# A change to a kernel

A Trainium2 kernel in Tile for eight cores. Each change is traced through the code before it is run; then its result is given, and at the end why.

## The inputs

From the reference program:

~~~python
kernel_name = 'mk_adj_ffn_d1_adj_r2_f63699'
~~~

The reference program's inputs, by name, type and shape, before any split over the cores:

~~~text
x: bfloat16 [16, 512, 128]
adj: bfloat16 [16, 512, 512]
L0_gnn_Wq: bfloat16 [128, 128]
L0_gnn_Wk: bfloat16 [128, 128]
L0_gnn_Wv: bfloat16 [128, 128]
L0_gnn_Wo: bfloat16 [128, 128]
L0_gnn_bo: bfloat16 [128]
L0_ffn_router_w: bfloat16 [8, 128]
L0_ffn_w1: bfloat16 [8, 341, 128]
L0_ffn_w2: bfloat16 [8, 128, 341]
L0_ffn_w3: bfloat16 [8, 341, 128]
~~~

## The kernel

This version passes the check below.

~~~python
from concourse import mybir
from concourse.libnrt import PhysicalAddress, get_dma_mask_from_physical, logical_to_physical_core_id
from concourse.masks import make_identity
BF = mybir.dt.bfloat16
F32 = mybir.dt.float32
U32 = mybir.dt.uint32
ALU = mybir.AluOpType
ACT = mybir.ActivationFunctionType
AX = mybir.AxisListType
SH = ("core_a", "core_b", "hbm")
GROUPS = [list(range(8))]
H = 341
KT = [(0, 128), (128, 128), (256, 85)]
W3O = 352
W2O = 704
SIG = 2.0**-59
LSIG = 40.8956838
WC = 1088
def input_shard_spec():
    return {
        "x": (SH, None, None),
        "adj": (SH, None, None),
        "L0_ffn_w1": (SH, None, None),
        "L0_ffn_w2": (SH, None, None),
        "L0_ffn_w3": (SH, None, None),
    }
def kernel(tc, ins, outs):
    nc = tc.nc
    x, adj, out = ins["x"], ins["adj"], outs[0]
    V, S, G, PE, SP = nc.vector, nc.scalar, nc.gpsimd, nc.tensor, nc.sync
    ET = mybir.EngineType
    with (
        tc.sbuf_pool(name="const", bufs=1) as cp,
        tc.sbuf_pool(name="work", bufs=3) as wp,
        tc.psum_pool(name="acc", bufs=2) as pa,
        tc.manual_schedule(engines={ET.PE, ET.Activation, ET.DVE, ET.Pool}),
    ):
        x_sb = cp.tile([128, 2, 4, 128], BF, name="x_sb")
        wn = cp.tile([128, 4, 128], BF, name="wn")
        rw = cp.tile([8, 128], BF, name="rw")
        bo_b = cp.tile([128, 128], BF, name="bo_b")
        adj_sb = cp.tile([128, 2, 4, 512], BF, name="adj_sb")
        w13 = cp.tile([128, 2, 3, 128], BF, name="w13")
        w2n = cp.tile([128, H], BF, name="w2n")
        warm = cp.tile([128, 1], F32, name="warm")
        ident = cp.tile([128, 128], BF, name="ident")
        identf = cp.tile([128, 128], F32, name="identf")
        mhalf = cp.tile([128, 4], F32, name="mhalf")
        eps6 = cp.tile([128, 1], F32, name="eps6")
        epsl = cp.tile([128, 1], F32, name="epsl")
        sel4 = cp.tile([128, 4], BF, name="sel4")
        krow = cp.tile([128, 1], F32, name="krow")
        iota8i = cp.tile([128, 8], mybir.dt.int32, name="iota8i")
        iota8 = cp.tile([128, 8], F32, name="iota8")
        wqT = cp.tile([128, 2, 4, 32], BF, name="wqT")
        wkT = cp.tile([128, 2, 4, 32], BF, name="wkT")
        wvT = cp.tile([128, 128], BF, name="wvT")
        wo_pad = cp.tile([128, 2, 4, 32], BF, name="wo_pad")
        woT = cp.tile([128, 2, 128], BF, name="woT")
        rwT = cp.tile([128, 8], F32, name="rwT")
        wown = cp.tile([128, WC], BF, name="wown")
        wall = cp.tile([128, 8, WC], BF, name="wall")
        qT = cp.tile([128, 2, 2, 512], BF, name="qT")
        kT = cp.tile([128, 2, 2, 512], BF, name="kT")
        vp = cp.tile([128, 2, 4, 8, 32], BF, name="vp")
        adjT = cp.tile([128, 2, 4, 512], BF, name="adjT")
        nmT = cp.tile([128, 2, 512], BF, name="nmT")
        x2 = cp.tile([128, 2, 4, 128], F32, name="x2")
        xb = cp.tile([128, 2, 4, 128], F32, name="xb")
        xn2T = cp.tile([128, 2, 512], BF, name="xn2T")
        gd = nc.dram_tensor("gd", [2, 8, 4, 128], BF)
        gb = cp.tile([128, 2, 2560], BF, name="gb")
        gm = cp.tile([128, 2, 2, 512], BF, name="gm")
        wpk = cp.tile([128, 2, 3, 256], BF, name="wpk")
        w2pk = cp.tile([128, 3, 2, 128], BF, name="w2pk")
        sel = cp.tile([32, 2, 4, 128], BF, name="sel")
        gates = cp.tile([128, 2, 8, 4], BF, name="gates")
        ys = cp.tile([128, 2, 512], BF, name="ys")
        every = cp.tile([128, 2, 8, 512], BF, name="every")
        V.memset(warm[:], 0.0)
        S.dma_start(out=wn[:, 0], in_=ins["L0_gnn_Wq"][:, :])
        SP.dma_start(out=x_sb[:, 0], in_=x[0].rearrange("(p t) c -> p t c", t=4))
        SP.dma_start(out=wn[:, 1], in_=ins["L0_gnn_Wk"][:, :])
        SP.dma_start(out=adj_sb[:, 0], in_=adj[0].rearrange("(p t) k -> p t k", t=4))
        S.activation(warm[:], warm[:], ACT.Exp)
        SP.dma_start(out=wn[:, 2], in_=ins["L0_gnn_Wv"][:, :])
        SP.dma_start(out=x_sb[:, 1], in_=x[1].rearrange("(p t) c -> p t c", t=4))
        SP.dma_start(out=adj_sb[:, 1], in_=adj[1].rearrange("(p t) k -> p t k", t=4))
        for i, n in enumerate(["w1", "w3"]):
            w = ins["L0_ffn_" + n]
            SP.dma_start(out=w13[:, i, 0:2], in_=w[0, 0:256].rearrange("(k p) c -> p k c", p=128))
            SP.dma_start(out=w13[0:85, i, 2], in_=w[0, 256:341])
        SP.dma_start(out=w2n[:], in_=ins["L0_ffn_w2"][0])
        SP.dma_start(out=wn[:, 3], in_=ins["L0_gnn_Wo"][:, :])
        SP.dma_start(out=rw[:], in_=ins["L0_ffn_router_w"][:, :])
        SP.dma_start(
            out=bo_b[:], in_=ins["L0_gnn_bo"][:].rearrange("(o c) -> o c", o=1).to_broadcast([128, 128])
        )
        make_identity(nc, ident[:])
        G.memset(mhalf[:], -0.5)
        G.memset(eps6[:], 1e-6)
        G.memset(epsl[:], 1e-6 * SIG)
        V.memset(wqT[:], 0.0)
        V.memset(wkT[:], 0.0)
        V.memset(vp[:, 0], 0.0)
        V.memset(vp[:, 0, :, :, 16:17], 1.0)
        i32 = ident[:].rearrange("p (h j) -> p h j", j=32)[:, :, 16]
        V.tensor_copy(identf[:], ident[:])
        V.tensor_copy(sel4[:], i32)
        V.tensor_reduce(krow[:], i32, AX.X, ALU.add)
        G.memset(every[:, 0].bitcast(F32), 0.0)
        def late_consts():
            G.memset(every[:, 1].bitcast(F32), 0.0)
            G.memset(vp[:, 1], 0.0)
            G.memset(vp[:, 1, :, :, 16:17], 1.0)
            G.memset(wo_pad[:], 0.0)
            G.memset(wown[:, 341:352], 0.0)
            G.memset(wown[:, 693:704], 0.0)
            G.memset(wown[:, W2O + 256 : W2O + 384], 0.0)
            for hf in range(2):
                for t in range(4):
                    G.tensor_copy(
                        sel[:, hf, t].rearrange("k (e r) -> k e r", r=32),
                        ident[0:32, hf * 16 : hf * 16 + 16]
                        .rearrange("k (e t o) -> k e t o", t=4, o=1)[:, :, t]
                        .to_broadcast([32, 4, 32]),
                    )
            G.iota(iota8i[:], pattern=[[1, 8]], base=0, channel_multiplier=0)
            G.tensor_copy(iota8[:], iota8i[:])
        pools = {}
        nm_ = [0]
        def psb(dt=F32, name="m"):
            n = 512 if dt == F32 else 1024
            nm_[0] += 1
            if "pro" in pools and nm_[0] % 2 == 0:
                return pools["s"].tile([128, n], dt, name=name, tag="s")
            if "m" in pools:
                return pools["m"].tile([128, n], dt, name=name, tag="m")
            return pa.tile([128, n], dt, name=name, tag="acc")
        def prep_qkv():
            pw = psb(BF, "pw")
            for i in range(2):
                PE.transpose(pw[:, i * 128 : i * 128 + 128], wn[:, i], ident[:])
            S.activation(
                wqT[:, :, :, 0:16], pw[:, 0:128].rearrange("p (g h d) -> p g h d", g=2, d=16), ACT.Copy, scale=0.25
            )
            S.copy(wkT[:, :, :, 0:16], pw[:, 128:256].rearrange("p (g h d) -> p g h d", g=2, d=16))
        def prep_v():
            pw = psb(BF, "pwv")
            PE.transpose(pw[:, 0:128], wn[:, 2], ident[:])
            S.copy(wvT[:], pw[:, 0:128])
        def prep_w13():
            pw2 = psb(BF, "pw2")
            for i in range(2):
                for k, (o, n) in enumerate(KT):
                    PE.transpose(pw2[:, i * 352 + o : i * 352 + o + n], w13[0:n, i, k], ident[0:n, 0:n])
            V.tensor_copy(
                wown[:, 0:704].rearrange("p (a n) -> p a n", a=2)[:, :, 0:341],
                pw2[:, 0:704].rearrange("p (a n) -> p a n", a=2)[:, :, 0:341],
            )
        def prep_w2():
            pw3 = psb(BF, "pw3")
            for k, (o, n) in enumerate(KT):
                PE.transpose(pw3[0:n, k * 128 : k * 128 + 128], w2n[:, o : o + n], ident[:])
            V.tensor_copy(wown[:, W2O : W2O + 256], pw3[:, 0:256])
            V.tensor_copy(wown[0:85, W2O + 256 : W2O + 384], pw3[0:85, 256:384])
        def prep_wo0():
            V.tensor_copy(wo_pad[:, :, :, 0:16], wn[:, 3].rearrange("p (g h d) -> p g h d", g=2, d=16))
        def prep_wo():
            pw4 = psb(BF, "pw4")
            for g in range(2):
                PE.transpose(
                    pw4[:, g * 128 : g * 128 + 128], wo_pad[:, g].rearrange("p h d -> p (h d)"), ident[:]
                )
            PE.transpose(pw4[:, 256:264], rw[:], ident[0:8, 0:8])
            V.tensor_copy(woT[:], pw4[:, 0:256].rearrange("p (g c) -> p g c", g=2))
            V.tensor_copy(rwT[:], pw4[:, 256:264])
        def ln_stats(src, tag):
            st = wp.tile([128, 4, 6], F32, name="st" + tag, tag="st")
            mv = wp.tile([128, 4, 2], F32, name="mv" + tag, tag="mv")
            rs = wp.tile([128, 4], F32, name="rs" + tag, tag="rs")
            for t in range(4):
                V.bn_stats(st[:, t], src[:, t])
            for t in range(4):
                V.bn_aggr(mv[:, t], st[:, t])
            return mv, rs
        def ln_rstd(mv, rs):
            G.tensor_tensor(rs[:], rs[:], mhalf[:], ALU.pow)
        def ln_apply(src, xn, mv, rs):
            for t in range(4):
                V.tensor_scalar(xn[:, t], src[:, t], mv[:, t, 0:1], rs[:, t : t + 1], ALU.subtract, ALU.mult)
        xnT = {}
        def ln1(b):
            xnT[b] = wp.tile([128, 512], BF, name="xnT", tag="xnT", bufs=2)
            xn = wp.tile([128, 4, 128], BF, name="xn", tag="xn", bufs=2)
            mv, rs = ln_stats(x_sb[:, b], "a%d" % b)
            V.tensor_scalar(rs[:], mv[:, :, 1], 1e-5, None, ALU.add)
            return xn, mv, rs
        def ln1b(b, a):
            xn, mv, rs = a
            ln_apply(x_sb[:, b], xn, mv, rs)
        def ln1c(b, a):
            xn = a[0]
            pt = psb(BF, "pt")
            for t in range(4):
                PE.transpose(pt[:, t * 128 : t * 128 + 128], xn[:, t], ident[:])
            V.tensor_copy(xnT[b][:], pt[:, 0:512])
        pqk = {}
        def qk_mm(b, g):
            pk = psb(F32, "pk")
            pq = psb(F32, "pq")
            PE.matmul(pk[:], wkT[:, g].rearrange("p h d -> p (h d)"), xnT[b][:], start=True, stop=True)
            PE.matmul(pq[:], wqT[:, g].rearrange("p h d -> p (h d)"), xnT[b][:], start=True, stop=True)
            pqk[b, g] = pq, pk
        def q_ev(b, g):
            if b == 0 and g == 0:
                S.copy(qT[:, g, b], pqk[b, g][0][:])
            elif b == 0:
                V.tensor_copy(qT[:, g, b], pqk[b, g][0][:])
            else:
                V.tensor_tensor(qT[:, g, b], pqk[b, g][0][:], nmT[:, g], ALU.add)
        def k_ev(b, g):
            if b == 1 or g == 1:
                S.activation(kT[:, g, b], pqk[b, g][1][:], ACT.Identity, bias=krow[:])
            else:
                V.tensor_scalar(kT[:, g, b], pqk[b, g][1][:], krow[:], None, ALU.add)
        def vproj(b):
            p = psb(F32, "pv")
            for t in range(4):
                PE.matmul(
                    p[:, t * 128 : t * 128 + 128], xnT[b][:, t * 128 : t * 128 + 128], wvT[:], start=(t == 0), stop=(t == 3)
                )
            pv_ = p[:, 0:512].rearrange("p (t h d) -> p t h d", t=4, d=16)
            if b:
                S.copy(vp[:, b, :, :, 0:16], pv_)
            else:
                V.tensor_copy(vp[:, b, :, :, 0:16], pv_)
        def adj_prep(b, half, eng):
            p = psb(BF, "padj")
            for kk in range(2):
                kt = half * 2 + kk
                for qt in range(4):
                    PE.transpose(
                        p[:, (kk * 4 + qt) * 128 : (kk * 4 + qt) * 128 + 128],
                        adj_sb[:, b, qt].rearrange("p (k t) -> p t k", t=4)[:, kt],
                        ident[:],
                    )
            d = adjT[:, b, half * 2 : half * 2 + 2].rearrange("p a q -> p (a q)")
            if eng is S:
                S.activation(d, p[:, 0:1024], ACT.Identity, bias=epsl[:], scale=SIG)
            else:
                V.tensor_scalar(d, p[:, 0:1024], 1e-6, SIG, ALU.add, ALU.mult)
        gr = {}
        def gram():
            pg = gr[0] = psb(F32, "pgram")
            for i, w in enumerate((wqT, wkT)):
                for g in range(2):
                    m = w[:, g].rearrange("p h d -> p (h d)")
                    PE.matmul(
                        pg[:, (i * 2 + g) * 128 : (i * 2 + g) * 128 + 128], m, m, start=(i + g == 0), stop=(i + g == 2)
                    )
        def score_flag():
            pg = gr[0]
            rr = cp.tile([128, 2, 2], F32, name="rr")
            rm = gr[1] = cp.tile([128, 2], BF, name="rm")
            for h in range(4):
                V.tensor_reduce(
                    rr[h * 32 : h * 32 + 32].rearrange("p a b -> p (a b)"),
                    pg[h * 32 : h * 32 + 32, 0:512].rearrange("p (a n) -> p a n", a=4)[:, :, h * 32 : h * 32 + 32],
                    AX.X,
                    ALU.add,
                    apply_absolute_value=True,
                )
            V.tensor_tensor(rm[:], rr[:, :, 0], rr[:, :, 1], ALU.max)
        def score_flag2():
            pg, rm = psb(F32, "pgmax"), gr[1]
            for i in range(2):
                PE.matmul(
                    pg[0:1, i * 128 : 128 + i * 128], rm[:, i : i + 1], ident[:], start=(i == 0), stop=(i == 1)
                )
            r2 = cp.tile([1, 2], F32, name="r2")
            fl = cp.tile([1, 1], mybir.dt.int32, name="fl")
            V.tensor_reduce(r2[:], pg[0:1, 0:256].rearrange("p (a n) -> p a n", a=2), AX.X, ALU.max)
            V.tensor_scalar(fl[:], r2[:, 0:1], r2[:, 1:2], 0.0605, ALU.mult, ALU.is_gt)
            return fl
        def true_max():
            for b in range(2):
                if b == 0:
                    q_, k_ = qT[:, :, 0], kT[:, :, 0]
                else:
                    mv, rs = ln_stats(x_sb[:, 1], "f")
                    V.tensor_scalar(rs[:], mv[:, :, 1], 1e-5, None, ALU.add)
                    S.activation(rs[:], rs[:], ACT.Sqrt)
                    V.reciprocal(rs[:], rs[:])
                    xn = wp.tile([128, 4, 128], BF, name="xnm", tag="xn", bufs=2)
                    ln_apply(x_sb[:, 1], xn, mv, rs)
                    pt = psb(BF, "ptm")
                    for t in range(4):
                        PE.transpose(pt[:, t * 128 : t * 128 + 128], xn[:, t], ident[:])
                    xm = wp.tile([128, 512], BF, name="xm", tag="xm", bufs=1)
                    V.tensor_copy(xm[:], pt[:, 0:512])
                    qkm = wp.tile([128, 4, 512], BF, name="qkm", tag="pr", bufs=5)
                    for g in range(2):
                        for i, w in enumerate((wqT, wkT)):
                            p = psb(F32, "pqkm")
                            PE.matmul(p[:], w[:, g].rearrange("p h d -> p (h d)"), xm[:], start=True, stop=True)
                            V.tensor_copy(qkm[:, i * 2 + g], p[:])
                    q_, k_ = qkm[:, 0:2], qkm[:, 2:4]
                nmn = wp.tile([128, 4, 2, 4, 32], BF, name="nmn", tag="nmn", bufs=1)
                V.memset(nmn[:], 0.0)
                for t in range(4):
                    la = wp.tile([128, 512], F32, name="la", tag="la", bufs=1)
                    S.activation(la[:], adj_sb[:, b, t], ACT.Ln, bias=eps6[:])
                    mx = wp.tile([128, 8], F32, name="mx", tag="mx", bufs=2)
                    for g in range(2):
                        for h in range(4):
                            p = psb(F32, "psm")
                            PE.matmul(
                                p[:, 0:512],
                                q_[h * 32 : h * 32 + 32, g, t * 128 : t * 128 + 128],
                                k_[h * 32 : h * 32 + 32, g],
                                start=True,
                                stop=True,
                            )
                            sm = wp.tile([128, 512], F32, name="sm", tag="sm", bufs=1)
                            V.tensor_tensor(
                                sm[:].rearrange("q (t p) -> q t p", t=4),
                                p[:, 0:512].rearrange("q (t p) -> q t p", t=4),
                                la[:].rearrange("q (p t) -> q t p", t=4),
                                ALU.add,
                            )
                            V.tensor_reduce(mx[:, g * 4 + h : g * 4 + h + 1], sm[:], AX.X, ALU.max)
                    V.tensor_scalar(
                        nmn[:, t, :, :, 16], mx[:].rearrange("p (g h) -> p g h", g=2), -1.0, LSIG, ALU.mult, ALU.add
                    )
                for g in range(2):
                    p = psb(BF, "pnm")
                    for t in range(4):
                        PE.transpose(
                            p[:, t * 128 : t * 128 + 128], nmn[:, t, g].rearrange("p h j -> p (h j)"), ident[:]
                        )
                    if b == 0:
                        V.tensor_tensor(qT[:, g, 0], qT[:, g, 0], p[:, 0:512], ALU.add)
                    else:
                        V.tensor_copy(nmT[:, g], p[:, 0:512])
            S.activation(warm[:], warm[:], ACT.Exp)
        oT = {}
        po = {}
        sp_ = {}
        ex_ = {}
        pr_ = {}
        UN = [(b, g, kt, hp) for b in range(2) for g in range(2) for kt in range(4) for hp in range(2)]
        def smat(i):
            if i >= 32:
                return
            b, g, kt, hp = UN[i]
            p = pools["s"].tile([128, 1024], F32, name="ps", tag="s")
            for hh in range(2):
                h = hp * 2 + hh
                PE.matmul(
                    p[:, hh * 512 : hh * 512 + 512],
                    kT[h * 32 : h * 32 + 32, g, b, kt * 128 : kt * 128 + 128],
                    qT[h * 32 : h * 32 + 32, g, b],
                    start=True,
                    stop=True,
                )
            sp_[i] = p
        def expu(i):
            b, g, kt, hp = UN[i]
            if hp == 0:
                pr_[i // 2] = wp.tile([128, 4, 512], BF, name="pr", tag="pr", bufs=5)
            ex = ex_[i] = wp.tile([128, 2, 512], BF, name="ex", tag="ex", bufs=8)
            S.activation(ex[:].rearrange("p a q -> p (a q)"), sp_.pop(i)[:], ACT.Exp)
        def mulu(i):
            b, g, kt, hp = UN[i]
            ex = ex_.pop(i)
            E = G if i in POOLU else V
            E.tensor_tensor(
                pr_[i // 2][:, hp * 2 : hp * 2 + 2],
                ex[:],
                adjT[:, b, kt : kt + 1].to_broadcast([128, 2, 512]),
                ALU.mult,
            )
        def pv(j):
            if j < 0:
                return
            b, g, kt, _ = UN[2 * j]
            if kt == 0:
                po[b, g] = pa.tile([128, 512], F32, name="po", tag="acc")
            pr = pr_.pop(j)
            for h in range(4):
                PE.matmul(
                    po[b, g][h * 32 : h * 32 + 32, :],
                    vp[:, b, kt, g * 4 + h],
                    pr[:, h],
                    start=(kt == 0),
                    stop=(kt == 3),
                )
        nrm = {}
        def norm_a(b, g, eng):
            ob = wp.tile([128, 512], BF, name="ob", tag="ob")
            if eng is S:
                S.copy(ob[:], po[b, g][:])
            else:
                V.tensor_copy(ob[:], po[b, g][:])
            nrm[b, g] = ob
        def norm_b(b, g):
            ob = nrm[b, g]
            pd = psb(F32, "pd")
            for t in range(4):
                PE.matmul(
                    pd[:, t * 4 : t * 4 + 4], ob[:, t * 128 : t * 128 + 128], sel4[:], start=(t == 0), stop=(t == 3)
                )
            rf = wp.tile([128, 16], F32, name="rf", tag="rf")
            rd = wp.tile([128, 16, 32], BF, name="rd", tag="rd")
            V.reciprocal(rf[:], pd[:, 0:16])
            rfb = rf[:].rearrange("p (a o) -> p a o", o=1).to_broadcast([128, 16, 32])
            if b:
                S.copy(rd[:], rfb)
            else:
                V.tensor_copy(rd[:], rfb)
            nrm[b, g] = ob, rd
        def norm_c(b, g):
            ob, rd = nrm[b, g]
            pd = psb(F32, "pd2")
            for t in range(4):
                PE.matmul(
                    pd[:, t * 128 : t * 128 + 128],
                    rd[:, t * 4 : t * 4 + 4].rearrange("p h j -> p (h j)"),
                    ident[:],
                    start=(t == 0),
                    stop=(t == 3),
                )
            o = wp.tile([128, 512], BF, name="o", tag="o", bufs=4)
            V.tensor_tensor(o[:], ob[:], pd[:], ALU.mult)
            oT[b, g] = o
        pst = {}
        def post_xb(b):
            G.tensor_tensor(
                xb[:, b], x_sb[:, b], bo_b[:].rearrange("p (o c) -> p o c", o=1).to_broadcast([128, 4, 128]), ALU.add
            )
        def post_a(b):
            p = psb(F32, "pwo")
            n = 0
            for t in range(4):
                for g in range(2):
                    PE.matmul(
                        p[:, t * 128 : t * 128 + 128],
                        oT[b, g][:, t * 128 : t * 128 + 128],
                        woT[:, g],
                        start=(n == 0),
                        stop=(n == 7),
                    )
                    n += 1
            V.tensor_tensor(x2[:, b], xb[:, b], p[:, 0:512].rearrange("p (t c) -> p t c", t=4), ALU.add)
        def post_a2(b):
            mv, rs = ln_stats(x2[:, b], "b%d" % b)
            V.tensor_scalar(rs[:], mv[:, :, 1], 1e-5, None, ALU.add)
            pst[b] = (mv, rs)
        def post_a3(b):
            ln_rstd(*pst[b])
        def post_b(b):
            xnf = wp.tile([128, 4, 128], F32, name="xnf", tag="xnf", bufs=2)
            mv, rs = pst[b]
            if b:
                nb = wp.tile([128, 4], F32, name="nb", tag="nb")
                V.scalar_tensor_tensor(nb[:], mv[:, :, 0], -1.0, rs[:], ALU.mult, ALU.mult)
                for t in range(4):
                    S.activation(xnf[:, t], x2[:, b, t], ACT.Identity, bias=nb[:, t : t + 1], scale=rs[:, t : t + 1])
            else:
                ln_apply(x2[:, b], xnf, mv, rs)
            pst[b] = xnf
        def post_b2(b):
            xnf = pst[b]
            pt = psb(F32, "pt2")
            for t in range(4):
                PE.transpose(pt[:, t * 128 : t * 128 + 128], xnf[:, t], identf[:])
            xfT = wp.tile([128, 512], F32, name="xfT", tag="xfT", bufs=2)
            S.copy(xfT[:], pt[:])
            G.tensor_copy(xn2T[:, b], xfT[:])
            pst[b] = xfT
        def post_c(b):
            xfT = pst[b]
            pl = psb(F32, "pl")
            for t in range(4):
                PE.matmul(
                    pl[:, t * 8 : t * 8 + 8], xfT[:, t * 128 : t * 128 + 128], rwT[:], start=(t == 0), stop=(t == 3)
                )
            T = lambda n: wp.tile([128, 4, 8], F32, name=n, tag=n, bufs=2)
            lg, tv, tf, ee, et, er, m1, m2 = [T(n) for n in ("lg", "tv", "tf", "ee", "et", "er", "m1", "m2")]
            ti = wp.tile([128, 4, 8], U32, name="ti", tag="ti", bufs=2)
            V.tensor_copy(lg[:].rearrange("p t e -> p (t e)"), pl[:, 0:32])
            pst[b] = (lg, tv, tf, ee, et, er, m1, m2, ti)
        def post_c2(b):
            lg, tv, tf, ee, et, er, m1, m2, ti = pst[b]
            for t in range(4):
                V.max(tv[:, t], lg[:, t])
            V.tensor_tensor(ee[:], lg[:], tv[:, :, 0:1].to_broadcast([128, 4, 8]), ALU.subtract)
        def post_cx(b):
            lg, tv, tf, ee, et, er, m1, m2, ti = pst[b]
            if b == 0:
                S.activation(ee[:], ee[:], ACT.Exp)
            else:
                S.activation(et[:], ee[:], ACT.Tanh, scale=0.5)
        def post_c3(b):
            lg, tv, tf, ee, et, er, m1, m2, ti = pst[b]
            for t in range(4):
                V.max_index(ti[:, t], tv[:, t], lg[:, t])
            E = V
            E.tensor_copy(tf[:], ti[:])
        def post_c4(b):
            lg, tv, tf, ee, et, er, m1, m2, ti = pst[b]
            i8 = iota8[:].rearrange("p (o e) -> p o e", o=1).to_broadcast([128, 4, 8])
            V.tensor_tensor(m1[:], i8, tf[:, :, 0:1].to_broadcast([128, 4, 8]), ALU.is_equal)
            V.tensor_tensor(m2[:], i8, tf[:, :, 1:2].to_broadcast([128, 4, 8]), ALU.is_equal)
            E = V
            E.tensor_tensor(m1[:], m1[:], m2[:], ALU.add)
            pst[b] = (ee, et, er, m1)
        def post_e1(b):
            ee, et, er, m1 = pst[b]
            V.tensor_scalar(er[:], et[:], -1.0, 1.0, ALU.mult, ALU.add)
        def post_e2(b):
            ee, et, er, m1 = pst[b]
            V.reciprocal(er[:], er[:])
        def post_e3(b):
            ee, et, er, m1 = pst[b]
            V.scalar_tensor_tensor(ee[:], et[:], 1.0, er[:], ALU.add, ALU.mult)
        def post_d(b):
            ee, et, er, m1 = pst[b]
            zz = wp.tile([128, 4], F32, name="zz", tag="zz", bufs=2)
            V.tensor_reduce(zz[:], ee[:], AX.X, ALU.add)
            V.tensor_tensor(m1[:], m1[:], ee[:], ALU.mult)
            pst[b] = m1, zz
        def post_d1(b):
            m1, zz = pst[b]
            z2 = wp.tile([128, 4], F32, name="z2", tag="z2", bufs=2)
            V.tensor_reduce(z2[:], m1[:], AX.X, ALU.add)
            pst[b] = m1, zz, z2
        def post_d1a(b):
            m1, zz, z2 = pst[b]
            V.scalar_tensor_tensor(z2[:], zz[:], 1e-9, z2[:], ALU.mult, ALU.add)
        def post_d1b(b):
            m1, zz, z2 = pst[b]
            V.reciprocal(z2[:], z2[:])
        def post_d1c(b):
            m1, zz, z2 = pst[b]
            V.tensor_tensor(
                gates[:, b].rearrange("p e t -> p t e"), m1[:], z2[:].rearrange("p (t o) -> p t o", o=1).to_broadcast([128, 4, 8]), ALU.mult
            )
        def post_d2(b):
            pg = psb(BF, "pg")
            PE.transpose(pg[0:32, 0:128], gates[:, b].rearrange("p e t -> p (e t)"), ident[:])
            gt = wp.tile([32, 128], BF, name="gt", tag="gt", bufs=2)
            V.tensor_copy(gt[:], pg[0:32, 0:128])
            pst[b] = gt
            SP.dma_start(out=gd[b].rearrange("e t p -> (e t) p"), in_=gt[:])
            SP.dma_start(
                out=gb[:, b],
                in_=gd[b : b + 1, 3:8].rearrange("o e t p -> o (e t p)").to_broadcast([128, 2560]),
            )
        def post_gm(b, hf):
            p = psb(F32, "pgm")
            for t in range(4):
                PE.matmul(
                    p[:, t * 128 : t * 128 + 128],
                    sel[:, hf, t],
                    pst[b][:],
                    start=(t == 0),
                    stop=(t == 3),
                )
            S.copy(gm[:, b, hf], p[:])
        py = {}
        FT = []
        for b in range(2):
            for c in "abcdef0011223344556677" if b else "001122abc33d44e55f6677":
                if c.isdigit():
                    e = int(c)
                    FT.append((b, e, 1 if (b, e, 0) in FT else 0))
                else:
                    FT.append((b, -1, ord(c) - 97))
        NF = len(FT)
        def pack_w13(j):
            for i, w0 in enumerate((0, W3O)):
                G.tensor_copy(
                    wpk[:, i, j].rearrange("p (e r) -> p e r", e=8), wall[:, :, w0 + 256 + j * 32 : w0 + 288 + j * 32]
                )
        def pack_w2(j):
            for e in range(4):
                G.tensor_copy(
                    w2pk[e * 32 : e * 32 + 32, j],
                    wall[j * 32 : j * 32 + 32, :, W2O + 256 : W2O + 384].rearrange("p (f e) c -> p f e c", f=2)[:, :, e],
                )
        xg_ = {}
        ph_ = {}
        hh_ = {}
        def xgate(b, e, eng):
            xg = wp.tile([128, 512], BF, name="xg", tag="xg", bufs=6)
            eng.tensor_tensor(xg[:], xn2T[:, b], gb[:, b, e * 512 - 1536 : e * 512 - 1024], ALU.mult)
            xg_[b, e] = xg
        def xgate_pe(b, e):
            pgb = psb(F32, "pgb")
            for t in range(4):
                PE.matmul(
                    pgb[:, t * 128 : t * 128 + 128],
                    ident[0:32, e * 4 + t : e * 4 + t + 1].to_broadcast([32, 128]),
                    pst[b][:],
                    start=(t == 0),
                    stop=(t == 3),
                )
            xg = wp.tile([128, 512], BF, name="xg", tag="xg", bufs=6)
            V.tensor_tensor(xg[:], xn2T[:, b], pgb[:], ALU.mult)
            xg_[b, e] = xg
        def ffn_in(i):
            if i >= NF:
                return
            b, e, k = FT[i]
            p1 = pools["h"].tile([128, 512], F32, name="p1", tag="h")
            p3 = pools["h"].tile([128, 512], F32, name="p3", tag="h")
            if e < 0:
                c0 = (k % 2) * 128
                l1, l3, r3 = wpk[:, 0, k // 2, c0 : c0 + 128], wpk[:, 1, k // 2, c0 : c0 + 128], xn2T[:, b]
            else:
                c0 = k * 128
                l1, l3, r3 = wall[:, e, c0 : c0 + 128], wall[:, e, W3O + c0 : W3O + c0 + 128], xg_[b, e][:]
            PE.matmul(p1[:], l1, xn2T[:, b], start=True, stop=True)
            PE.matmul(p3[:], l3, r3, start=True, stop=True)
            ph_[i] = p1, p3
        def ffn_act(i):
            b, e, k = FT[i]
            p1, p3 = ph_.pop(i)
            sl = wp.tile([128, 512], BF, name="sl", tag="sl", bufs=8)
            S.activation(sl[:], p1[:], ACT.Silu)
            hh = wp.tile([128, 512], BF, name="hh", tag="hh" if e >= 0 else "hp", bufs=6)
            V.tensor_tensor(hh[:], sl[:], p3[:], ALU.mult)
            hh_[i] = hh
        def hgate(i, eng):
            b, e, k = FT[i]
            hg = wp.tile([128, 512], BF, name="hg", tag="hg", bufs=6)
            eng.tensor_tensor(hg[:], hh_[i][:], gm[:, b, k % 2], ALU.mult)
            hh_[i] = hg
        def ffn_out(i):
            b, e, k = FT[i]
            first, last = b not in py, i % (NF // 2) == NF // 2 - 1
            if first:
                py[b] = pa.tile([128, 512], F32, name="py", tag="acc")
            hh = hh_.pop(i)
            w = w2pk[:, k // 2, k % 2] if e < 0 else wall[:, e, W2O + k * 128 : W2O + k * 128 + 128]
            for t in range(4):
                PE.matmul(
                    py[b][:, t * 128 : t * 128 + 128],
                    hh[:, t * 128 : t * 128 + 128],
                    w,
                    start=(first and t == 0),
                    stop=(last and t == 3),
                )
        def root_of(arm):
            return logical_to_physical_core_id(arm.logical - arm.logical % 8, arm.node_id_4, trn_type="TRN2")
        def final_send(b, cc):
            V.tensor_tensor(ys[:, b], py[b][:], x2[:, b].rearrange("p t c -> p (t c)"), ALU.add)
            for arm in tc.SwitchCoreId([ET.Pool], n=256):
                rank = arm.logical % 8
                root = root_of(arm)
                if rank:
                    pa_ = PhysicalAddress.from_phys(root, node_id=arm.node_id_4)
                    cc.remote_dma(
                        every[:, b, rank],
                        ys[:, b],
                        remote_sem=cc.sems[b],
                        pid=pa_.pnc,
                        routing_id=pa_.rid,
                        dma_engine_mask=get_dma_mask_from_physical(arm.pa.phys, root),
                    )
        def final_recv(b, cc):
            S.copy(every[:, b, 0], ys[:, b])
            for arm in tc.SwitchCoreId([ET.Pool], n=256):
                root = root_of(arm)
                if arm.logical % 8 == 0:
                    cc.wait_entry_barrier(synchronizes=[every[:, b, 1:8]])
                    inc = 0
                    for r in range(1, 8):
                        ph = logical_to_physical_core_id(arm.logical + r, arm.node_id_4, trn_type="TRN2")
                        inc += bin(get_dma_mask_from_physical(ph, root)).count("1")
                    cc.wait_inc(cc.sems[b], inc, acquire=[every[:, b, 1:8]])
            SP.dma_start(
                out=out.rearrange("(r b) (p t) c -> b p r (t c)", b=2, t=4)[b],
                in_=every[:, b],
            )
        POOLU = {1, 4, 7, 10, 13, 16, 19, 24, 26}
        st = {}
        def a1(k):
            st["a1"] = ln1(1)
        AT = {
            0: [lambda: vproj(0)],
            1: [lambda: st.update(a=ln1(1))],
            2: [lambda: adj_prep(0, 1, V)],
            3: [lambda: ln_rstd(*st["a"][1:]), prep_w13],
            4: [prep_w2, prep_wo0],
            5: [lambda: ln1b(1, st["a"])],
            6: [prep_wo],
            7: [lambda: ln1c(1, st["a"])],
            9: [lambda: qk_mm(1, 0), lambda: q_ev(1, 0)],
            10: [lambda: k_ev(1, 0)],
            11: [lambda: qk_mm(1, 1), lambda: q_ev(1, 1)],
            12: [lambda: k_ev(1, 1)],
            13: [lambda: adj_prep(1, 0, V)],
            14: [lambda: norm_a(0, 0, S), lambda: post_xb(0)],
            15: [lambda: vproj(1)],
            16: [lambda: norm_b(0, 0)],
            17: [lambda: adj_prep(1, 1, V)],
            18: [lambda: norm_c(0, 0), lambda: norm_a(0, 1, S)],
            19: [lambda: norm_b(0, 1)],
            20: [lambda: norm_c(0, 1)],
            21: [lambda: post_a(0)],
            22: [lambda: post_a2(0), lambda: post_a3(0)],
            24: [lambda: post_b(0)],
            26: [lambda: post_b2(0)],
            27: [lambda: norm_a(1, 0, S)],
            28: [lambda: post_c(0)],
            29: [lambda: post_c2(0), lambda: post_c3(0), lambda: post_cx(0)] + [lambda j=j: pack_w13(j) for j in range(3)],
            30: [lambda: post_c4(0), lambda: post_d(0), lambda: post_d1(0), lambda: post_xb(1)],
            31: [lambda: post_d1a(0), lambda: post_d1b(0), lambda: post_d1c(0)] + [lambda j=j: pack_w2(j) for j in range(3)],
        }
        PVS = {5: [0], 7: [1], 9: [2], 10: [3], 12: [4], 14: [5], 16: [6], 17: [7], 20: [8], 22: [9], 24: [10], 26: [11],
               28: [12], 30: [13]}
        def step(i):
            expu(i)
            for f in AT.get(i, []):
                f()
            for j in PVS.get(i, []):
                pv(j)
            mulu(i)
            smat(i + 2)
        with (
            tc.psum_pool(name="pss", bufs=2) as pools["s"],
            tc.psum_pool(name="psm", bufs=2) as pools["m"],
        ):
            pools["pro"] = 1
            st["a"] = ln1(0)
            ln_rstd(*st["a"][1:])
            G.memset(nmT[:], 0.0)
            prep_qkv()
            gram()
            score_flag()
            ln1b(0, st["a"])
            fl = score_flag2()
            ln1c(0, st["a"])
            qk_mm(0, 0)
            q_ev(0, 0)
            k_ev(0, 0)
            qk_mm(0, 1)
            q_ev(0, 1)
            k_ev(0, 1)
            prep_v()
            rv = nc.values_load(
                fl[:], min_val=0, max_val=1, skip_runtime_bounds_check_because="the comparison writes 0 or 1"
            )
            with tc.If(rv, preferred_fallthrough_block=False):
                true_max()
            pools.pop("pro")
            smat(0)
            smat(1)
            adj_prep(0, 0, V)
            late_consts()
            for i in range(7):
                step(i)
            with tc.collective(replica_groups=GROUPS, shared_outs=[wall[:]], sems=1) as cc:
                (recv,) = cc.sems
                inc = cc.remote_dma_broadcast_einops(wall[:], wown[:], remote_sem=recv, repeat="R p f -> S p R f")
                for i in range(7, 25):
                    step(i)
                cc.wait_inc(recv, inc, acquire=[wall[:]])
            for i in range(25, 32):
                step(i)
            S.activation(warm[:], warm[:], ACT.Silu)
            norm_b(1, 0)
            post_d2(0)
            pv(14)
            xgate_pe(0, 0)
            norm_c(1, 0)
            pv(15)
            norm_a(1, 1, S)
            post_gm(0, 0)
            xgate_pe(0, 1)
            norm_b(1, 1)
        pools.pop("m")
        FA = {
            0: [lambda: xgate_pe(0, 2)],
            1: [lambda: norm_c(1, 1)],
            2: [lambda: post_gm(0, 1)],
            3: [lambda: post_a(1)],
            4: [lambda: post_a2(1), lambda: post_a3(1)],
            9: [lambda: post_b(1)],
            11: [lambda: post_b2(1)],
            13: [lambda: post_c(1)],
            14: [lambda: post_c2(1), lambda: post_cx(1)],
            15: [lambda: post_c3(1)],
            16: [lambda: post_c4(1), lambda: post_e1(1)],
            17: [lambda: post_e2(1), lambda: post_e3(1)],
            18: [lambda: post_d(1)],
            19: [lambda: post_d1(1), lambda: post_d1a(1), lambda: post_d1b(1), lambda: post_d1c(1)],
            20: [lambda: post_d2(1)],
            21: [lambda: post_gm(1, 0)],
            22: [lambda: post_gm(1, 1)],
            23: [lambda: xgate_pe(1, 0)],
            25: [lambda: xgate_pe(1, 1)],
            27: [lambda: xgate_pe(1, 2)],
        }
        XG = {2: [(0, 4, G)], 5: [(0, 3, V), (0, 5, G)], 10: [(0, 6, G)], 12: [(0, 7, G)],
              30: [(1, 3, V), (1, 4, G)], 32: [(1, 5, G)], 33: [(1, 6, G)], 35: [(1, 7, G)]}
        HG = {6: [(6, G)], 7: [(7, G)], 8: [(8, G)], 11: [(11, G)], 14: [(14, G)], 17: [(17, G)],
              23: [(22, G)], 24: [(23, G)], 25: [(24, G)], 26: [(25, G)], 27: [(26, G)], 28: [(27, G)]}
        LAG = [2] * NF
        for i in (6, 7, 8, 11, 14, 17, 22, 23, 24, 25, 26, 27):
            LAG[i] = 5
        OUTS = {}
        for i in range(NF):
            OUTS.setdefault(min(i + LAG[i], NF), []).append(i)
        with (
            tc.psum_pool(name="psh", bufs=6, reuse_waits="tile") as pools["h"],
            tc.collective(replica_groups=GROUPS, shared_outs=[every[:]], sems=2) as cc,
        ):
            ffn_in(0)
            ffn_in(1)
            for i in range(NF):
                ffn_act(i)
                for a in HG.get(i, []):
                    hgate(*a)
                for a in XG.get(i, []):
                    xgate(*a)
                for f in FA.get(i, []):
                    f()
                ffn_in(i + 2)
                for j in OUTS.get(i, []):
                    ffn_out(j)
                if i == NF // 2 + 1:
                    final_send(0, cc)
                if i == NF // 2 + 17:
                    final_recv(0, cc)
            for j in OUTS[NF]:
                ffn_out(j)
            final_send(1, cc)
            final_recv(1, cc)
~~~

## The check

Each version is built for the chip and then run in the instruction-level simulator with its race detector on. The run must end, and the outputs must be finite and agree with the reference within bounds. A version can fail by a data race, a semaphore race, a deadlock, NaN or inf, wrong values, a read of memory that it has not written, or a refusal by the build. The simulator fills memory that was never written with NaN and refuses most reads of bytes that still belong to an earlier tile. Tile gives a tile its slot at its first write; tiles of one tag take their slots in the order in which the code first writes them, while other ready work may be reordered; a deadlock over slots is found when the kernel is built. The race detector takes semaphore waits and drains, with what follows from them, as order. Queue order serves between TensorE's matmuls and transposes, except in the row-tile case below; on another engine it does not order a compute instruction's write after an earlier compute instruction's read, whatever the distance. It also counts as data races, when nothing orders them, two engines on one PSUM bank and 32-partition quadrant, reads included; two matmuls from different row tiles of one tiling mode into one bank and quadrant; and two Pool instructions in which different Q7 cores both read or both write the same 16 partitions, the cores being counted from each operand's start partition. A wait on an engine's compute instruction covers its earlier compute instructions. Most reads of SBUF or PSUM bytes last written under another tensor's name are refused, padding included.

## Change 1, to the kernel above

~~~diff
--- before.py
+++ after.py
@@ -462,13 +462,7 @@
         def post_b(b):
             xnf = wp.tile([128, 4, 128], F32, name="xnf", tag="xnf", bufs=2)
             mv, rs = pst[b]
-            if b:
-                nb = wp.tile([128, 4], F32, name="nb", tag="nb")
-                V.scalar_tensor_tensor(nb[:], mv[:, :, 0], -1.0, rs[:], ALU.mult, ALU.mult)
-                for t in range(4):
-                    S.activation(xnf[:, t], x2[:, b, t], ACT.Identity, bias=nb[:, t : t + 1], scale=rs[:, t : t + 1])
-            else:
-                ln_apply(x2[:, b], xnf, mv, rs)
+            ln_apply(x2[:, b], xnf, mv, rs)
             pst[b] = xnf
         def post_b2(b):
             xnf = pst[b]
@@ -630,7 +624,11 @@
             p1, p3 = ph_.pop(i)
             sl = wp.tile([128, 512], BF, name="sl", tag="sl", bufs=8)
             S.activation(sl[:], p1[:], ACT.Silu)
-            hh = wp.tile([128, 512], BF, name="hh", tag="hh" if e >= 0 else "hp", bufs=6)
+            hh = wp.tile([128, 512], BF, name="hh", tag="hh" if e >= 0 else "hp", bufs=6 if e >= 0 else 7)
+            if i in ACTC:
+                h3 = wp.tile([128, 512], BF, name="h3", tag="h3", bufs=3)
+                S.copy(h3[:], p3[:])
+                p3 = h3
             V.tensor_tensor(hh[:], sl[:], p3[:], ALU.mult)
             hh_[i] = hh
         def hgate(i, eng):
@@ -685,7 +683,7 @@
                 out=out.rearrange("(r b) (p t) c -> b p r (t c)", b=2, t=4)[b],
                 in_=every[:, b],
             )
-        POOLU = {1, 4, 7, 10, 13, 16, 19, 24, 26}
+        POOLU = {1, 4, 7, 10, 13, 16, 19, 22, 25}
         st = {}
         def a1(k):
             st["a1"] = ln1(1)
@@ -789,29 +787,32 @@
             2: [lambda: post_gm(0, 1)],
             3: [lambda: post_a(1)],
             4: [lambda: post_a2(1), lambda: post_a3(1)],
-            9: [lambda: post_b(1)],
-            11: [lambda: post_b2(1)],
-            13: [lambda: post_c(1)],
-            14: [lambda: post_c2(1), lambda: post_cx(1)],
-            15: [lambda: post_c3(1)],
-            16: [lambda: post_c4(1), lambda: post_e1(1)],
-            17: [lambda: post_e2(1), lambda: post_e3(1)],
-            18: [lambda: post_d(1)],
-            19: [lambda: post_d1(1), lambda: post_d1a(1), lambda: post_d1b(1), lambda: post_d1c(1)],
-            20: [lambda: post_d2(1)],
-            21: [lambda: post_gm(1, 0)],
-            22: [lambda: post_gm(1, 1)],
-            23: [lambda: xgate_pe(1, 0)],
-            25: [lambda: xgate_pe(1, 1)],
-            27: [lambda: xgate_pe(1, 2)],
+            7: [lambda: post_b(1)],
+            9: [lambda: post_b2(1)],
+            11: [lambda: post_c(1)],
+            12: [lambda: post_c2(1), lambda: post_cx(1)],
+            13: [lambda: post_c3(1)],
+            14: [lambda: post_c4(1), lambda: post_e1(1)],
+            15: [lambda: post_e2(1)],
+            16: [lambda: post_e3(1)],
+            17: [lambda: post_d(1)],
+            18: [lambda: post_d1(1)],
+            19: [lambda: post_d1a(1), lambda: post_d1b(1)],
+            20: [lambda: post_d1c(1)],
+            22: [lambda: post_d2(1)],
+            23: [lambda: post_gm(1, 0)],
+            24: [lambda: post_gm(1, 1), lambda: xgate_pe(1, 0)],
+            26: [lambda: xgate_pe(1, 1)],
+            28: [lambda: xgate_pe(1, 2)],
         }
         XG = {2: [(0, 4, G)], 5: [(0, 3, V), (0, 5, G)], 10: [(0, 6, G)], 12: [(0, 7, G)],
-              30: [(1, 3, V), (1, 4, G)], 32: [(1, 5, G)], 33: [(1, 6, G)], 35: [(1, 7, G)]}
+              31: [(1, 3, V), (1, 4, G)], 32: [(1, 5, G)], 34: [(1, 6, G)], 36: [(1, 7, G)]}
+        ACTC = set(range(3, 22, 2))
         HG = {6: [(6, G)], 7: [(7, G)], 8: [(8, G)], 11: [(11, G)], 14: [(14, G)], 17: [(17, G)],
-              23: [(22, G)], 24: [(23, G)], 25: [(24, G)], 26: [(25, G)], 27: [(26, G)], 28: [(27, G)]}
+              25: [(22, G)], 26: [(23, G)], 27: [(24, G)], 28: [(25, G)], 29: [(26, G)], 30: [(27, G)]}
         LAG = [2] * NF
         for i in (6, 7, 8, 11, 14, 17, 22, 23, 24, 25, 26, 27):
-            LAG[i] = 5
+            LAG[i] = 5 if i < 22 else 7
         OUTS = {}
         for i in range(NF):
             OUTS.setdefault(min(i + LAG[i], NF), []).append(i)
~~~

### Trace

**Step 1. The hunks in order.**
- `post_b`: the `nb` tile and the four ScalarE activations go. Both batches use `ln_apply` on VectorE, from `x2`, `mv`, `rs` into `xnf`.
- `ffn_act`: tag `hp` goes from 6 to 7 slots. A new tag `h3` has 3 slots of [128, 512] bf16. For `i in ACTC`, ScalarE copies `p3` to `h3` and VectorE multiplies from there.
- `POOLU`: units 24 and 26 become 22 and 25.
- `FA`: the chain for batch 1 moves, from `post_b(1)` at 7 to `xgate_pe(1, 2)` at 28.
- `XG`: batch 1 entries move to 31, 32, 34, 36. `ACTC` is the odd numbers 3 to 21.
- `HG`: units 22 to 27 move to trips 25 to 30. `LAG` for them is 7.

**Step 2. `post_b(1)` on VectorE.** `pst[1] = (mv, rs)` comes from `post_a2(1)` at trip 4, and GpSimd's pow in `post_a3(1)` fills `rs` in the same trip. `post_b(1)` at 7 follows both. The operands are fp32 SBUF tensors with two [128, 1] fp32 scalars, which the Trainium skill allows when the two share a dtype. `nb` has no reader left, and `xnf` is written whole over t = 0..3.

**Step 3. The `h3` path.** `S.copy(h3[:], p3[:])` reads PSUM fp32 and writes SBUF bf16, which ScalarE may do. `V.tensor_tensor(hh[:], sl[:], p3[:], ALU.mult)` then has two bf16 SBUF inputs, both from partition 0, so the quadrant hazard does not arise. At i = 3, 5, 7 the three `h3` slots fill. At i = 9 ScalarE waits on the VectorE read of trip 3, which stands earlier in VectorE's order and depends only on earlier ScalarE work. No cycle forms.

Can the matmul into the reused bank overtake the new reader? `psh` has 6 slots, three pairs. `ffn_in(i + 2)` takes the pair of i-1, whose `p1` and `p3` were read in `ffn_act(i-1)`. Both readers are recorded accesses of those tiles, so Tile's release covers the ScalarE read.

**Step 4. `POOLU`.** Unit 22 is (1, 0, 3, 0), since 22 = 16 + 6, and fills `pr_[11][:, 0:2]`. `pv(11)` stands in step 26. Unit 25 is the second half of `pr_[12]`, and `pv(12)` stands in step 28. Both writes precede the read. `pr_[11]` takes the slot of `pr_[6]`, read by `pv(6)` in step 16. In step 22 the pow for `post_a3(0)` precedes the Pool multiply. Unit 25 is issued after `cc.wait_inc(recv, ...)`, a delay only, because the broadcast was sent in step 7's block. The Pool operands start at partition 0, so the cores agree.

**Step 5. `FA` order.** The chain runs b(7), b2(9), c(11), c2 and cx(12), c3(13), c4 and e1(14), e2(15), e3(16), d(17), d1(18), d1a and d1b(19), d1c(20), d2(22). The `pst[1]` tuples match: `post_c4` leaves four names for e1 to d, `post_d` leaves two, `post_d1` leaves three, and `post_d2` replaces them by `gt`. `post_gm(1, 0)` at 23 and `post_gm(1, 1)` at 24 read `gt`.
`xn2T[:, 1]` is written by trip 9, and `ffn_in(22)`, in trip 20, is its first reader.

**Step 6. `FT`, gates and lags.** Batch 0 is indices 0..21 and batch 1 is 22..43. Indices 22..27 are packed units a..f, and 28 onward are experts 0..7 in pairs.
- `xg_[1, 0]` at 24 serves `ffn_in(28)` in trip 26. Expert 1 at 26 serves trip 28, expert 2 at 28 serves trip 30, and expert 3 at 31 serves trip 32. Expert 4 at 31 serves 34, expert 5 at 32 serves 36, expert 6 at 34 serves 38, and expert 7 at 36 serves 40.
- `hgate(22)` at 25 follows the `gm` copies at 23 and 24. `hgate(27)` at 30 precedes `ffn_out(27)` at 34.
- `OUTS[29]` is [22], `OUTS[30]` is [23, 28], and `OUTS[44]` is [42, 43]. The first `py[1]` matmul is unit 22, and the last is 43 with its stop. `OUTS[22]` is [17, 20] and `OUTS[23]` is [21], so `final_send(0)` at 23 sees `py[0]` complete.

**Step 7. `acc` slots.** `py[0]` holds one of two from trip 2 to 23, and the `psb` tiles take the other in turn. `py[1]` begins at 29, after the last `psb` in trip 28. There is no slot cycle. `hg` peaks at five of six, and `hp` stays far below seven.

**Step 8. SBUF space, since two tags grow by 1024 × 3 and 1024 bytes per partition.**
Constant pool, large tiles: `x_sb` 2048, `wn` 1024, `rw` and `bo_b` 512, `adj_sb` 8192, `w13` 1536, `w2n` 682, `ident` and `identf` 768. Then `wqT`, `wkT`, `wvT`, `wo_pad`, `woT` 2304, `wown` 2176, `wall` 17408, `qT` and `kT` 8192, `vp` 4096, `adjT` 8192, `nmT` 2048. Then `x2` and `xb` 8192, `xn2T` 2048, `gb` 10240, `gm` 4096, `wpk` 3072, `w2pk` 1536, `sel` 2048, `gates` 128, `ys` 2048, `every` 16384. With about 168 bytes of small tiles this is 109138.
Work pool: `st`, `mv`, `rs` 432, `xnT` 2048, `xn` 2048, `pr` 20480, `ex` 16384, `nmn` 2048, `la` 2048, `mx` 64, `sm` 2048, `xm` 1024. Then `ob` 3072, `rf` 192, `rd` 3072, `o` 4096, `xnf` 4096, `xfT` 4096, eight router tags 2048, `ti` 256, `zz` and `z2` 64, `gt` 512, `xg` 6144, `sl` 8192, `hh`, `hp` and `hg` 18432, `nb` 48. The sum is 102944.

The earlier total is 212082 bytes without padding. The Trainium skill gives about 208 KiB usable on trn2, 224 less the 16 KiB descriptor scratch, which is 212992. The earlier version fits with under 1 KiB to spare.

**Step 9. After the change.** 212082 + 3072 + 1024 - 48 = 216130, which is 3138 bytes over 212992 before padding. Do the pools overlap in time? `cp` and `wp` are opened in the same `with` and stay open to the end, and slots of different tags are not shared. Nothing else in the diff shrinks a tile. The tile that cannot be placed makes the build refuse.

**Step 10. Weighing.** The traced order, operands, slots and banks close. What remains is the space sum, met at build time and on every schedule. Its uncertainty is the exact usable limit, which the skill gives as approximate. The forecast is a refusal for lack of SBUF space.

Verdict before the run: the build refuses it (chance of passing: 23 in 100).

### Result

The version was refused by the build.

~~~text
ValueError: Not enough space for pool "work" with 104.59375 kb per partition, max_allocated=0 in MemoryType.SB. There was 101 kb per partition left
Pool allocated at kernel.py:41
~~~

## Trying a fix

Steps 8 and 9 found this fault: pool "work" asks for 104.59375 kb where 101 kb is left, mainly the 4096 bytes of `h3` and `hp`. The repair must reuse space: `h3` and `xm` match `ob` in shape and do not overlap its life.

~~~diff
--- before.py
+++ after.py
@@ -298,5 +298,5 @@
                     for t in range(4):
                         PE.transpose(pt[:, t * 128 : t * 128 + 128], xn[:, t], ident[:])
-                    xm = wp.tile([128, 512], BF, name="xm", tag="xm", bufs=1)
+                    xm = wp.tile([128, 512], BF, name="xm", tag="ob")
                     V.tensor_copy(xm[:], pt[:, 0:512])
                     qkm = wp.tile([128, 4, 512], BF, name="qkm", tag="pr", bufs=5)
@@ -627,5 +627,5 @@
             hh = wp.tile([128, 512], BF, name="hh", tag="hh" if e >= 0 else "hp", bufs=6 if e >= 0 else 7)
             if i in ACTC:
-                h3 = wp.tile([128, 512], BF, name="h3", tag="h3", bufs=3)
+                h3 = wp.tile([128, 512], BF, name="h3", tag="ob")
                 S.copy(h3[:], p3[:])
                 p3 = h3
~~~

The pool falls by 3072 + 1024 bytes, from 107104 to 103008, or 100.59375 kb, below 101. `xm` ends before the first `ob` in step 14, and the last `ob` is read by `norm_c(1, 1)` in trip 1, before `h3` starts in trip 3. Three slots remain and each `h3` is read in its own trip, so no slot cycle is expected. The remaining risk is a race or order fault that the build refusal hid. Chance of passing: 88 in 100.

The patched version passed the check.

The run confirms that the smaller work pool can be placed and that no fault lay hidden behind the refusal, though the patched version was not run on a chip. The patch cures the fault and gives up nothing of the change. No run tested either line alone. "The repair must reuse space" is too strong: four `hp` slots and five `hg` slots would save the same 4096 bytes, since no more are live at once.

## Why change 1 failed

Both pools stay open together, so pool "work" must fit in what "const" leaves. The roughly 208 KiB usable is from the Trainium skill. With tiles padded to multiples of 32 bytes, the constant pool sums to 109408, which leaves 103584. Before the change the work pool took 103104, with 480 bytes spare on that limit. Removing `nb` returns 96 bytes, so the net growth is 4000 and the excess 3520.

On a chip. The build refuses this version, so no program exists and nothing reaches a chip.

The trace in hindsight. The forecast was right, and by the true cause. Steps 8 and 9 decided it. Their sums recount: 109138 and 102944 unpadded, then 216130. The 3138 excess was stated before padding; padding adds 270 bytes to the constant pool and 112 to the changed work pool.

Step 4 is false in "a delay only": `cc.wait_inc` holds no engine by default, and unit 25 touches no part of `wall`, so it is not delayed. Step 9 is inexact in "The tile that cannot be placed": the message refuses the whole pool, not one tile. Neither point alters the verdict.

The approximate usable limit was close enough for the verdict, but the message is too coarse to fix it to the byte. The pass of the patched version bears out the conclusion of steps 2 to 7 that the moved chain, the `h3` path and the new lags bring no race or deadlock.

To carry over. When a change adds a tag, raises `bufs` or enlarges the largest tile of a tag in a kernel whose pools nearly fill SBUF, total the pools that are open together, in bytes per partition with each slot padded to a multiple of 32, and compare the growth with the spare space.
